# First attention's opening: V evacuation moved to the scalar engine, value bias added in the V extension, first score stack loaded in two head pairs, chunk schedule shifted

A Trainium2 kernel in raw Bass, reviewed for correctness before it was run.

## The reference

~~~python
import numpy as np
import jax
import jax.numpy as jnp
def _softmax(x, axis=-1):
    return jax.nn.softmax(x, axis=axis)
def _gelu(x):
    return jax.nn.gelu(x, approximate=True)
def _silu(x):
    return jax.nn.silu(x)
def _sigmoid(x):
    return jax.nn.sigmoid(x)
def _layernorm(x, axis=-1, eps=1e-05):
    m = jnp.mean(x, axis=axis, keepdims=True)
    v = jnp.var(x, axis=axis, keepdims=True)
    return (x - m) / jnp.sqrt(v + eps)
def _scatter_add(tgt, idx, src, axis=0):
    return tgt.at[idx].add(src)
def _segment_sum(src, seg, n):
    return jax.ops.segment_sum(src, seg, n)
kernel_name = 'mk_hybrid_d1_jaxref_r8_ef69be'
def setup_inputs(seed: int=0):
    np.random.seed(seed)
    _w = jnp.asarray
    def _L0_attn_a_setup():
        import jax, jax.numpy as jnp
        import numpy as np
        NUM_HEADS = 32
        HIDDEN = 256
        HEAD_DIM = HIDDEN // NUM_HEADS
        BATCH = 2
        SEQ = 256
        STD = 0.02
        def _split_heads(x):
            b, s, _ = x.shape
            return x.reshape(b, s, NUM_HEADS, HEAD_DIM).transpose(0, 2, 1, 3)
        key = jax.random.key(seed)
        ks = jax.random.split(key, 9)
        def w(k):
            return jax.random.normal(k, (HIDDEN, HIDDEN), dtype=jnp.float32) * STD
        return {'hidden_states': jax.random.normal(ks[0], (BATCH, SEQ, HIDDEN), dtype=jnp.float32), 'Wq': w(ks[1]), 'bq': jnp.zeros((HIDDEN,), jnp.float32), 'Wk': w(ks[2]), 'bk': jnp.zeros((HIDDEN,), jnp.float32), 'Wv': w(ks[3]), 'bv': jnp.zeros((HIDDEN,), jnp.float32), 'Wo': w(ks[4]), 'bo': jnp.zeros((HIDDEN,), jnp.float32)}
    _L0_attn_a_in = _L0_attn_a_setup()
    def _L0_attn_b_setup():
        import jax, jax.numpy as jnp
        import numpy as np
        B, L, D = (2, 256, 256)
        H, HK = (32, 8)
        HD = D // H
        W = 128
        key = jax.random.key(seed)
        ks = jax.random.split(key, 5)
        s = 1.0 / np.sqrt(D).astype(np.float32)
        return {'x': jax.random.normal(ks[0], (B, L, D), jnp.float32), 'wq': jax.random.normal(ks[1], (D, D), jnp.float32) * s, 'wk': jax.random.normal(ks[2], (D, HK * HD), jnp.float32) * s, 'wv': jax.random.normal(ks[3], (D, HK * HD), jnp.float32) * s, 'wo': jax.random.normal(ks[4], (D, D), jnp.float32) * s}
    _L0_attn_b_in = _L0_attn_b_setup()
    def _L0_ffn_setup():
        import jax, jax.numpy as jnp
        import numpy as np
        def _sparsify_2to4(h):
            B, S, I = h.shape
            g = h.reshape(B, S, I // 4, 4)
            a = jnp.abs(g)
            _, idx = jax.lax.top_k(a, 2)
            pos = jnp.arange(4)
            mask = (pos == idx[..., 0:1]) | (pos == idx[..., 1:2])
            return (g * mask.astype(g.dtype)).reshape(B, S, I)
        key = jax.random.key(seed)
        k1, k2, k3, k4 = jax.random.split(key, 4)
        B, S, H, I = (4, 256, 256, 1024)
        x = jax.random.normal(k1, (B, S, H), dtype=jnp.float32)
        w_gate = jax.random.normal(k2, (H, I), dtype=jnp.float32) / np.sqrt(H)
        w_up = jax.random.normal(k3, (H, I), dtype=jnp.float32) / np.sqrt(H)
        w_down = jax.random.normal(k4, (I, H), dtype=jnp.float32) / np.sqrt(I)
        return {'x': x, 'w_gate': w_gate, 'w_up': w_up, 'w_down': w_down}
    _L0_ffn_in = _L0_ffn_setup()
    _d = {'L0_attn_a_hidden_states': _L0_attn_a_in['hidden_states'], 'L0_attn_a_Wq': _L0_attn_a_in['Wq'], 'L0_attn_a_bq': _L0_attn_a_in['bq'], 'L0_attn_a_Wk': _L0_attn_a_in['Wk'], 'L0_attn_a_bk': _L0_attn_a_in['bk'], 'L0_attn_a_Wv': _L0_attn_a_in['Wv'], 'L0_attn_a_bv': _L0_attn_a_in['bv'], 'L0_attn_a_Wo': _L0_attn_a_in['Wo'], 'L0_attn_a_bo': _L0_attn_a_in['bo'], 'L0_attn_b_wq': _L0_attn_b_in['wq'], 'L0_attn_b_wk': _L0_attn_b_in['wk'], 'L0_attn_b_wv': _L0_attn_b_in['wv'], 'L0_attn_b_wo': _L0_attn_b_in['wo'], 'L0_ffn_w_gate': _L0_ffn_in['w_gate'], 'L0_ffn_w_up': _L0_ffn_in['w_up'], 'L0_ffn_w_down': _L0_ffn_in['w_down']}
    _x0 = _d['L0_attn_a_hidden_states']
    _d['L0_attn_a_hidden_states'] = jax.random.normal(jax.random.fold_in(jax.random.key(seed), 1), (2, 1024, 256), dtype=_x0.dtype)
    del _x0
    return _d
def reference(L0_attn_a_hidden_states, L0_attn_a_Wq, L0_attn_a_bq, L0_attn_a_Wk, L0_attn_a_bk, L0_attn_a_Wv, L0_attn_a_bv, L0_attn_a_Wo, L0_attn_a_bo, L0_attn_b_wq, L0_attn_b_wk, L0_attn_b_wv, L0_attn_b_wo, L0_ffn_w_gate, L0_ffn_w_up, L0_ffn_w_down):
    def _L0_attn_a_ref(hidden_states, Wq, bq, Wk, bk, Wv, bv, Wo, bo):
        import jax, jax.numpy as jnp
        import numpy as np
        NUM_HEADS = 32
        HIDDEN = 256
        HEAD_DIM = HIDDEN // NUM_HEADS
        BATCH = 2
        SEQ = 256
        STD = 0.02
        def _split_heads(x):
            b, s, _ = x.shape
            return x.reshape(b, s, NUM_HEADS, HEAD_DIM).transpose(0, 2, 1, 3)
        scale = 1.0 / jnp.sqrt(jnp.float32(HEAD_DIM))
        q = _split_heads(hidden_states @ Wq + bq)
        k = _split_heads(hidden_states @ Wk + bk)
        v = _split_heads(hidden_states @ Wv + bv)
        scores = jnp.einsum('bhqd,bhkd->bhqk', q, k) * scale
        probs = jax.nn.softmax(scores, axis=-1)
        ctx = jnp.einsum('bhqk,bhkd->bhqd', probs, v)
        b, h, s, d = ctx.shape
        ctx = ctx.transpose(0, 2, 1, 3).reshape(b, s, h * d)
        return ctx @ Wo + bo
    def _L0_attn_b_ref(x, wq, wk, wv, wo):
        import jax, jax.numpy as jnp
        import numpy as np
        B, L, D = (2, 256, 256)
        H, HK = (32, 8)
        HD = D // H
        W = 128
        Bb, Ll, Dm = x.shape
        n_rep = H // HK
        q = (x @ wq).reshape(Bb, Ll, H, HD).transpose(0, 2, 1, 3)
        k = jnp.repeat((x @ wk).reshape(Bb, Ll, HK, HD), n_rep, axis=2).transpose(0, 2, 1, 3)
        v = jnp.repeat((x @ wv).reshape(Bb, Ll, HK, HD), n_rep, axis=2).transpose(0, 2, 1, 3)
        scores = jnp.einsum('bhqd,bhkd->bhqk', q, k) / jnp.float32(np.sqrt(HD))
        i = jnp.arange(Ll)[:, None]
        j = jnp.arange(Ll)[None, :]
        amask = jnp.where((j >= i - W) & (j < i), jnp.float32(-10000000000.0), jnp.float32(0.0))
        attn = jax.nn.softmax(scores + amask[None, None, :, :], axis=-1)
        out = jnp.einsum('bhqk,bhkd->bqhd', attn, v).reshape(Bb, Ll, Dm)
        return out @ wo
    def _L0_ffn_ref(x, w_gate, w_up, w_down):
        import jax, jax.numpy as jnp
        import numpy as np
        def _sparsify_2to4(h):
            B, S, I = h.shape
            g = h.reshape(B, S, I // 4, 4)
            a = jnp.abs(g)
            _, idx = jax.lax.top_k(a, 2)
            pos = jnp.arange(4)
            mask = (pos == idx[..., 0:1]) | (pos == idx[..., 1:2])
            return (g * mask.astype(g.dtype)).reshape(B, S, I)
        h = jax.nn.silu(jnp.einsum('bsh,hi->bsi', x, w_gate)) * jnp.einsum('bsh,hi->bsi', x, w_up)
        h_sparse = _sparsify_2to4(h)
        return jnp.einsum('bsi,ih->bsh', h_sparse, w_down)
    x = L0_attn_a_hidden_states
    x = x + _L0_attn_a_ref(_layernorm(x, axis=-1), L0_attn_a_Wq, L0_attn_a_bq, L0_attn_a_Wk, L0_attn_a_bk, L0_attn_a_Wv, L0_attn_a_bv, L0_attn_a_Wo, L0_attn_a_bo)
    x = x + _L0_ffn_ref(_layernorm(x, axis=-1), L0_ffn_w_gate, L0_ffn_w_up, L0_ffn_w_down)
    x = x + _L0_attn_b_ref(_layernorm(x, axis=-1), L0_attn_b_wq, L0_attn_b_wk, L0_attn_b_wv, L0_attn_b_wo)
    x = x + _L0_ffn_ref(_layernorm(x, axis=-1), L0_ffn_w_gate, L0_ffn_w_up, L0_ffn_w_down)
    return x
_drawn_inputs = setup_inputs
def setup_inputs(seed=0):
    import zlib
    import numpy as np
    out = dict(_drawn_inputs(seed))
    spreads = {'L0_attn_a_bq': (0.0, 0.8),
     'L0_attn_a_bk': (0.0, 0.8),
     'L0_attn_a_bv': (0.0, 0.1),
     'L0_attn_a_bo': (0.0, 0.1)}
    factors = {'L0_attn_a_Wq': 8.0, 'L0_attn_a_Wk': 7.761, 'L0_attn_a_Wv': 4.059}
    for name, (base, spread) in spreads.items():
        noise = np.random.default_rng([zlib.crc32(name.encode()), seed]).standard_normal(out[name].shape)
        drawn = base * np.exp(spread * noise) if base else spread * noise
        out[name] = jnp.asarray(drawn.astype(out[name].dtype))
    for name, factor in factors.items():
        out[name] = (out[name] * factor).astype(out[name].dtype)
    return out
~~~

## The kernel before

This version passed the check below.

Parts that the change does not touch are left out, as marked.

~~~python
from contextlib import ExitStack
import concourse.bass as bass
from concourse import mybir
F32 = mybir.dt.float32
BF16 = mybir.dt.bfloat16
F32R = mybir.dt.float32r
ALU = mybir.AluOpType
ACT = mybir.ActivationFunctionType
AX = mybir.AxisListType
P = 128
BATCH, SEQ, D = 2, 1024, 256
TOKENS = BATCH * SEQ
TILES = TOKENS // P
BT = SEQ // P
DK = D // P
HEADS, HD = 32, 8
KV_HEADS = 8
WINDOW = 128
MASK = -10000000000.0
SCALE = 1.0 / float(HD) ** 0.5
EPS = 1e-5
INNER = 1024
BANK = 512
HALF = SEQ // BANK
GH = 4
GPB = HEADS // GH
GROUPS = BATCH * GPB
PARTS = 3
BLOCKS = 6
RUNS = ((0, 3), (3, 2), (5, 1))
ROWS = HD * BLOCKS
PAR = 64
UNITS = HALF * BT
CHUNKS = GH * BT
CPH = CHUNKS // HALF
LAG = 2
TILE_AT = 11
SHIFT = 3
TURN = 5
LEAD = CHUNKS - 2 * SHIFT
PRING = 4
CH = TOKENS // BANK
CT = BANK // P
BAND_AT = 7 * P
AREA = 23552
TWO_ONES = (1.0019378662109375, -1.0058441162109375)
VW = 32
# ... lines 48 to 55 left out
TAIL = 4
EVENTS = GH * UNITS + 2 * HALF
POOL_BANKS = (6, 0, 1, 7)
# ... lines 59 to 76 left out
TAIL_BANKS = (2, 3, 4, 5)
# ... lines 78 to 117 left out
BANK_OF, NEEDS = share_banks()
LAST_CTX = {BANK_OF["ctx", GROUPS - 1, qh] for qh in range(HALF)}
SPARE = tuple(b for b in sorted(POOL_BANKS, reverse=True) if b not in LAST_CTX)[:2]
SPARED = 1 + max(exp_event(0, GROUPS - 1, TAIL - 1, GH - 1, False), turn_event(0, GROUPS - 1, 1))
WEIGHT_STEPS = {(GROUPS - 3, 8): (2, 0), (GROUPS - 3, 9): (3, 0), (GROUPS - 3, 13): (2, 1), (GROUPS - 3, 15): (3, 1),
                (GROUPS - 2, 7): (0, 0), (GROUPS - 2, 8): (1, 0), (GROUPS - 2, 13): (0, 1), (GROUPS - 2, 15): (1, 1)}
MASKED_UNITS = [u for u in range(UNITS) if masked_blocks(u)]
MPG = len(MASKED_UNITS)
def hybrid_kernel(nc, x_in, wq_a, bq_a, wk_a, bk_a, wv_a, bv_a, wo_a, bo_a,
                  wq_b, wk_b, wv_b, wo_b, w_gate, w_up, w_down, out):
    ctx = ExitStack()
    with ctx:
        def sb(name, shape, dt=F32):
            return ctx.enter_context(nc.sbuf_tensor(name, shape, dt))
        def sem(name):
            return ctx.enter_context(nc.semaphore(name))
        def dram(name, shape, dt):
            return nc.dram_tensor(name, shape, dt, kind="Internal").ap()
# ... lines 136 to 152 left out
        ident = sb("ident", [P, P])
        ident_bf = sb("ident_bf", [P, P], BF16)
        wqkvo = [sb(f"wqkvo{i}", [P, DK, D]) for i in range(4)]
        wqo_b = [sb(f"wqo_b{i}", [P, DK, D]) for i in range(2)]
        wkv_b = [sb(f"wkv_b{i}", [P, DK, KV_HEADS * HD]) for i in range(2)]
        wu_hi = sb("wu_hi", [P, DK, INNER // P, P], F32R)
        wu_lo = sb("wu_lo", [P, DK, INNER // P, P], F32R)
        wd = sb("wd", [P, INNER // P, D])
        bqk = sb("bqk", [P, 2, DK])
        bv_rows = sb("bv_rows", [P, D])
        bo_rows = sb("bo_rows", [P, D])
        band = sb("band", [P, 15 * P])
        vsb_at = nc.sbuf_base
        vsb_a = sb("vsb_a", [P, GROUPS, BT, GH * HD])
        vsb_b = sb("vsb_b", [P, GROUPS, BT, HD])
        mneg = sb("mneg", [P, HALF, CPH])
        mres1 = sb("mres1", [P, HALF, CPH])
        mres2 = sb("mres2", [P, HALF, CPH])
        nought = sb("nought", [P, HALF, CPH])
# ... lines 172 to 233 left out
        CHUNK_BYTES = 4 * DK * BANK
# ... lines 235 to 243 left out
            return xn_b if k == 2 and c >= 2 else xn
        psum = ctx.enter_context(nc.psum_tensor("psum", [P, 8, BANK], F32))
        x_loaded = [sem(f"x_loaded{c}") for c in range(CH)]
        w_loaded = [sem("wa_loaded"), sem("wb_loaded")]
        wqk_loaded = sem("wqk_loaded")
        wf_loaded = sem("wf_loaded")
        bias_loaded = sem("bias_loaded")
        lead_stored = sem("lead_stored")
        stacks_stored = [sem(f"stacks_stored{i}") for i in range(10)]
        max_loaded = [sem(f"max_stack_loaded{i}") for i in range(2)]
        st_loaded = [sem(f"stack_loaded{i}") for i in range(2)]
        mrow_stored = sem("mrow_stored")
        mrow_loaded = sem("mrow_loaded")
        ctx_stored = sem("ctx_stored")
        sums_loaded = sem("sums_loaded")
        inv_stored = sem("inv_stored")
        ctx_loaded = [sem(f"ctx_loaded{i}") for i in range(2)]
        out_stored = sem("out_stored")
        const_ready = sem("const_ready")
# ... lines 263 to 280 left out
        QUARTERS = [
# ... lines 282 to 284 left out
        PCH = [2 * len(q) for q in QUARTERS]
        PBASE = [0, BATCH * PCH[0]]
        VCH = [BT // 2, 1]
        VBASE = [0, BATCH * VCH[0]]
        def v_bank(a, b, v):
            if a:
                return 7 if b else 4
            return 4 + v if b == 0 and v < V_EARLY else 6 + v % 2
        ORDER = [[(0, 0), (1, 0), (0, 1), (1, 1), (2, 0), (3, 0), (2, 1), (3, 1)],
# ... lines 294 to 304 left out
                return (4, 5)
            return (2, 3) if (k == 2 and c == 2) or (k % 2 and c == 0) else (6, 7)
        O_BANKS = [SPARE, (SPARE[0], BANK_OF["ctx", GROUPS - 1, 0]), (6, 7), (6, 7)]
        SD = 16 * len(RUNS)
        NQ = [len(q) for q in QUARTERS]
        QBASE = [0, BATCH * NQ[0]]
        w_a = [[wqkvo[0], wqkvo[1], wqkvo[2], wqkvo[3]], [wqo_b[0], wkv_b[0], wkv_b[1], wqo_b[1]]]
        STACK_DMAS = 64
        V_EARLY = 2
        V_CHUNKS = [(1, 5, CPH + 1, CPH + 3, CPH + 5, CPH + 7), (CPH + 3, CPH + 5, CPH + 7, CPH + 8)]
        V_TILES = BT // len(V_CHUNKS[1])
        P_CHUNKS = [range(0, CPH, 2), range(CPH + 2, CPH + 8, 2)]
        P_FIRST = [0, HALF + 1]
        def in_feed(a, g, c):
            return a == 1 and isinstance(g, int) and g == 0 and c < CPH
        def max_bank(a, g, c):
            return 6 if in_feed(a, g, c) else 2 + 2 * (c % 2)
        def turn_bank(a, g, qh):
            return 6 if in_feed(a, g, CPH * qh) else BANK_OF["turn", g, qh]
        SLOT = [0, 1, 2, 3, 0, 1, 2, 3] + [4, 5, 9, 6, 7, 8]
        def stored(slot, pairs):
# ... lines 326 to 330 left out
        def _(sp):
# ... lines 332 to 334 left out
                             x_in[b, half * BANK:(half + 1) * BANK].rearrange("(t p) d -> p t d", p=P)
                             ).then_inc(x_loaded[c], 16)
            load_x(0)
            for w, src in zip(wqkvo, (wq_a, wk_a)):
                sp.dma_start(w[:], src.rearrange("(k p) n -> p k n", p=P)).then_inc(wqk_loaded, 16)
            load_x(1)
            for i, src in enumerate((bq_a, bk_a)):
                sp.dma_start(bqk[:, i, :], src.rearrange("(m p) -> p m", p=P),
                             allow_slow_non_contiguous=True).then_inc(bias_loaded, 16)
            for dst, src in ((bv_rows, bv_a), (bo_rows, bo_a)):
                sp.dma_start(dst[:], src.rearrange("(o d) -> o d", o=1).to_broadcast((P, D))).then_inc(bias_loaded, 16)
            load_x(2)
            load_x(3)
            for w, src in zip(wqkvo[2:], (wv_a, wo_a)):
                sp.dma_start(w[:], src.rearrange("(k p) n -> p k n", p=P)).then_inc(w_loaded[0], 16)
            def load_weights_b():
                for w, src in zip((*wqo_b, *wkv_b), (wq_b, wo_b, wk_b, wv_b)):
                    sp.dma_start(w[:], src.rearrange("(k p) n -> p k n", p=P)).then_inc(w_loaded[1], 16)
            def load_dense_weights():
                for w, src in zip(w_raw, (w_gate, w_up)):
                    sp.dma_start(w, src.rearrange("(k p) n -> p k n", p=P)).then_inc(wf_loaded, 16)
                sp.dma_start(wd[:].rearrange("p (h r) n -> p h r n", h=2),
                             w_down.rearrange("(h p r) n -> p h r n", h=2, r=4)).then_inc(wf_loaded, 16)
            def store_rows(a, b, j, lo, hi, done):
                w, m, rows = QUARTERS[a][j]
                n = QBASE[a] + b * NQ[a] + j
                g0 = b * GPB + m * (P // HD // GH)
                for q_part, (blk, many) in enumerate(RUNS):
# ... lines 363 to 369 left out
                    else:
                        stacks = ((q_stacks, k_stacks), (q_stacks_b, None))[a][w]
                        dst = stacks[g0 + lo // (GH * HD):g0 + hi // (GH * HD), :, :, to, :].rearrange(
                            "g h d k t -> (g h d) k t")
                    sp.dma_start(dst, src).then_inc(done, 16)
            def split_whole(a, b, j):
                sp.wait_ge(lo_done, PBASE[a] + b * PCH[a] + ORDER[a].index((j, 1)) + 1)
            def store_stacks(a, b, quarters):
                for j in quarters:
# ... lines 379 to 390 left out
                    if a == 0 and b == 1 and j == 0:
                        for i in (0, 1):
                            sp.wait_ge(stacks_stored[SLOT[i]], SD)
                        load_max_stack(a, 1, 1)
            def store_first_stacks():
                for j in range(2):
                    split_whole(0, 0, j)
                    store_rows(0, 0, j, 0, GH * HD, lead_stored)
                sp.wait_ge(lead_stored, 2 * SD)
                load_max_stack(0, 0, 0)
                for j in range(2):
                    store_rows(0, 0, j, GH * HD, P, stacks_stored[SLOT[j]])
            def load_max_rows(a, g, buf):
                for row_half in range(2):
                    lo = PAR * row_half
                    qs = (q_stacks, q_stacks_b)[a]
                    sp.dma_start(q_max[lo:lo + ROWS, buf, :, :],
                                 qs[g].rearrange("a d k t -> (d k) a t")).then_inc(max_loaded[buf], 16)
                    keys = slice(row_half * BANK, (row_half + 1) * BANK)
                    if a == 0:
                        sp.dma_start(k_max[lo:lo + ROWS, buf, :, :],
                                     k_stacks[g, :, :, :, keys].rearrange(
                                         "a d k t -> (d k) a t")).then_inc(max_loaded[buf], 16)
                    else:
                        sp.dma_start(k_max_b[lo:lo + ROWS, buf, :],
                                     k_stacks_b[g, :, :, keys].rearrange("d k t -> (d k) t")
                                     ).then_inc(max_loaded[buf], 16)
            def load_st_rows(a, g, buf):
                for par in range(2):
# ... lines 420 to 423 left out
                    if a == 0:
                        sp.dma_start(k_st[lo:lo + ROWS, buf, :, :],
                                     k_stacks[g, par::2].rearrange("a d k t -> (d k) a t")).then_inc(st_loaded[buf], 16)
                    else:
                        sp.dma_start(k_st[lo:lo + ROWS, buf, 0, :],
                                     k_stacks_b[g].rearrange("d k t -> (d k) t")).then_inc(st_loaded[buf], 16)
            def load_max_stack(a, g, buf):
                if not isinstance(g, int) or g >= 2 or a:
                    sp.wait_ge(max_ready, CHUNKS * (GROUPS * a + g - 1))
# ... lines 433 to 450 left out
            def store_ctx(a, g, qh):
                sp.wait_ge(bank_freed, ctx_event(a, g, qh) + 1)
                sp.dma_start(ctx_rows[a][g, :, :, qh * BANK:(qh + 1) * BANK], ctx_sb[:, qh, :]).then_inc(ctx_stored, 16)
            def group(a, g, buf, first=False, ahead=2):
                if ahead >= 1:
                    load_st_stack(a, g + 1, 1 - buf)
# ... lines 457 to 467 left out
                else:
                    sp.wait_ge(max_ready, CHUNKS * GROUPS * (a + 1))
                    sp.wait_ge(inv_stored, 16 * (BATCH * a + 1))
                    for c in range(HALF):
                        load_inv(a, c)
# ... lines 473 to 483 left out
            def store_inverses(a, b):
                sp.wait_ge(isums_ready, BATCH * a + b + 1)
                sp.dma_start(inv_rows[a][b].rearrange("h (s c) -> h s c", c=2 * P),
                             isums[:, b, :]).then_inc(inv_stored, 16)
# ... lines 488 to 502 left out
            for a in range(2):
# ... lines 504 to 524 left out
                with sp.Fori(0, GPB // 2) as i:
                    group(a, 2 * i + 1, 1)
                    group(a, 2 * i + 2, 0)
                sp.wait_ge(ctx_stored, 16 * (HALF * (GROUPS * a + GPB) + 1))
                load_sums(a, 0)
                group(a, GPB + 1, 1)
# ... lines 531 to 542 left out
                store_inverses(a, 1)
                sp.wait_ge(inv_stored, 16 * BATCH * (a + 1))
                for c in (HALF, HALF + 1):
                    sp.wait_ge(o_ready, 8 * a + 2 * (c - 1))
# ... lines 547 to 555 left out
        def _(pe):
# ... lines 557 to 593 left out
            def project_v(a, b, v, tiles=None):
# ... lines 595 to 603 left out
                if n >= 2:
                    pe.wait_ge(v_done, n - 1)
                for t in tiles or range(per):
                    c, tok = divmod(b * SEQ + (v * per + t) * P, BANK)
                    for k in range(DK):
                        mm = pe.matmul(psum[:, v_bank(a, b, v), t * width:(t + 1) * width], xnT[:, c, k, tok:tok + P],
                                       w_a[a][2][:, k, :], start=(k == 0), stop=(k == DK - 1))
                if not tiles or tiles[-1] == per - 1:
                    mm.then_inc(v_ready, 1)
            def max_scores(a, g, buf, c):
                qh, head, qt = chunk_of(c)
                tile, n = qh * (BT // HALF) + qt, CHUNKS * (GROUPS * a + g) + c
                if c == 0:
                    pe.wait_ge(max_loaded[buf], loads(GROUPS * a + g, buf))
                    if in_feed(a, g, c):
                        pe.wait_ge(rest_done, PBASE[1] + PCH[1])
                if not isinstance(g, int) or n >= 2:
                    pe.wait_ge(max_used, n if in_feed(a, g, c) else n - 1)
                for half in (1, 0):
                    lo = PAR * half
                    mm = pe.matmul(psum[:, max_bank(a, g, c) + half, :],
                                   q_max[lo:lo + ROWS, buf, head, tile * P:(tile + 1) * P],
# ... lines 626 to 654 left out
            def times_v(a, g, buf, u, part, ahead):
                qh, kt = divmod(u, BT)
                if part == 0:
                    if a == 1 and u in MASKED_UNITS:
                        pe.wait_ge(masked, MPG * g + MASKED_UNITS.index(u) + 1)
                    else:
                        pe.wait_ge(bank_freed, exp_event(a, g, u, GH - 1, ahead) + 1)
                    if u == 0:
                        pe.wait_ge(vaug_ready, GROUPS * a + g + 1)
                    if kt == 0:
                        take_bank(a, "ctx", g, qh)
# ... lines 666 to 670 left out
                if part == 1:
                    mm.then_inc(pv_done, 1)
            def group(a, g, buf, first=False, ahead=True):
                for u in range(UNITS):
                    if u == TURN:
# ... lines 676 to 694 left out
            def project_tile(a, tile):
# ... lines 696 to 705 left out
                if c == 3 and t % 2 == 0:
                    pe.wait_ge(x_attended, 8 * a + 4 + pair + 1)
                for m in range(DK):
                    mm = pe.matmul(psum[:, O_BANKS[c][pair], t % 2 * D:(t % 2 + 1) * D],
# ... lines 710 to 716 left out
            def gate_up(f, c, h, leading=(), rows=range(4)):
# ... lines 718 to 721 left out
                def times_high(w_hi, w_lo, to, r):
                    for part in (w_hi, w_lo):
                        for k in range(DK):
                            pe.matmul(to, part[:, k, 4 * h + r, :], xd_hi[c][:, k, :],
                                      start=(part is w_hi and k == 0), stop=False)
                def times_low(w_hi, to, r, done):
                    for k in range(DK):
                        mm = pe.matmul(to, w_hi[:, k, 4 * h + r, :], xd_lo[c][:, k, :], start=False,
                                       stop=(k == DK - 1))
                    mm.then_inc(done, 1)
                for r in rows:
                    n = 32 * f + 8 * c + 4 * h + r
# ... lines 734 to 747 left out
                    if leading:
                        max_scores(1, 0, 0, leading[r])
            def down(f, c, first=0, last=INNER // P - 1, leading=()):
                half = INNER // P // 2
                pe.wait_ge(sparse_done, 8 * f + 2 * c + last // half + 1)
                if f == 0 and c == 2 and first == 0:
                    pe.wait_ge(v_done, VBASE[1] + VCH[1])
                if c == 1:
                    pe.wait_ge(xd_split, 2 * (4 * f + 3) + 2)
                for pair in range(2):
                    if c and first == 0:
                        pe.wait_ge(x_fed, 8 * f + 2 * (c - 1) + pair + 1)
                    for t in range(2):
                        tok = (2 * pair + t) * P
# ... lines 762 to 770 left out
            def attend(a):
# ... lines 772 to 777 left out
                for c in range(CPH * a, LEAD):
# ... lines 779 to 789 left out
                    if a == 0 and c == 1:
                        pe.wait_ge(v_done, V_EARLY)
                    if a == 0 and c == CPH + 3:
                        pe.wait_ge(rest_done, BATCH * PCH[a])
                        turn_max(a, 0, 0)
                    max_scores(a, 0, 0, c)
                pe.wait_ge(rest_done, PBASE[a] + BATCH * PCH[a])
                pe.wait_ge(v_done, VBASE[a] + BATCH * VCH[a])
                group(a, 0, 0, first=True)
                for i in range(0, (GROUPS - 2) // 2):
# ... lines 800 to 865 left out
        def _(act):
            def norm(k, c):
                n, lo = 4 * k + c, c % 2 * CT
                act.wait_ge(ln_mv, n + 1)
                if n == 0:
                    act.wait_ge(const_ready, 1)
                act.activation(std[:, lo:lo + CT], mv[:, lo:lo + CT, 1], ACT.Sqrt, bias=eps[:]).then_inc(ln_sd, 1)
            def copy_transposed(k, c):
                n = 4 * k + c
# ... lines 875 to 882 left out
            def high(a, b, i):
# ... lines 884 to 898 left out
                if a == 0:
                    act.activation(dst, psum[0:rows, proj_bank(a, b, i), :], ACT.Identity,
                                   bias=bqk[:, w, m:m + 1]).then_inc(hi_done, 1)
                else:
                    act.copy(dst, psum[0:rows, proj_bank(a, b, i), :]).then_inc(hi_done, 1)
            def middle(a, b, i):
                j, half = ORDER[a][i]
                w, m, rows = QUARTERS[a][j]
                n, s = PBASE[a] + b * PCH[a] + i, QBASE[a] + b * NQ[a] + j
                act.wait_ge(rest_done, n + 1)
                act.copy(parts[SLOT[s]][0:rows, 1, half * BANK:(half + 1) * BANK],
                         resid[a][n % 2][0:rows, :]).then_inc(mid_done, 1)
            def split_step(a, b, i):
                if i < PCH[a]:
                    high(a, b, i)
                if i:
                    middle(a, b, i - 1)
            def exps(a, g, u, ahead, like):
                G = GROUPS * a + g
                if not isinstance(g, int) or UNITS * G + u >= PRING:
                    act.wait_ge(pv_done, UNITS * G + u - PRING + 1)
                if in_tail(g, u):
                    for pair in range(GH // 2):
                        heads = slice(2 * pair, 2 * pair + 2)
                        act.wait_ge(st_ready, GH * (UNITS * G + u) + 2 * pair + 2)
                        act.activation(probs[:, u % PRING, heads, :].rearrange("p h t -> p (h t)"),
                                       psum[:, TAIL_BANKS[2 * pair]:TAIL_BANKS[2 * pair] + 2, :].rearrange(
# ... lines 926 to 932 left out
            def copy_turned(a, g, qh, like):
# ... lines 934 to 937 left out
                bank = psum[:, turn_bank(a, like, qh), :].bitcast(BF16)
                act.copy(mT[:, qh, :], bank[0:CPH * PARTS, 0:P]).then_inc(bank_freed, 1)
            def copy_ctx(a, g, qh, like):
                n = HALF * (GROUPS * a + g) + qh
                act.wait_ge(pv_done, UNITS * (GROUPS * a + g) + (qh + 1) * BT)
                if not isinstance(g, int) or n >= 2:
                    act.wait_ge(ctx_stored, 16 * (n - 1))
                act.copy(ctx_sb[:, qh, :], psum[:, BANK_OF["ctx", like, qh], :]).then_inc(bank_freed, 1)
            def group(a, g, like, first=False, ahead=True):
                for u in range(UNITS):
                    if u == LAG and not first:
# ... lines 949 to 960 left out
            def silu_and_size(f, c, h, turned=None):
                if c == 0 and h == 0:
                    act.wait_ge(ctx_stored, 16 * HALF * GROUPS * (f + 1))
                for r in range(5):
                    n = 32 * f + 8 * c + 4 * h + r
                    if r < 4:
                        act.wait_ge(gate_ready, n + 1)
                        if n >= 2:
                            act.wait_ge(hid_done, n - 1)
                        act.activation(gated[:, r % 2, :], psum[:, r % 2, :], ACT.Silu).then_inc(silu_done, 1)
                    if r == 4 and turned:
                        copy_transposed(*turned)
# ... lines 973 to 975 left out
                            act.wait_ge(wins_done, 3 * (8 * f + 2 * c + h))
                        act.activation(mag[:, r - 1, :], hid[:, c % 2, 4 * h + r - 1, :],
                                       ACT.Abs).then_inc(mag_done, 1)
            def stacks_out(a, quarters):
                n = QBASE[a] + BATCH * NQ[a]
                for i in sorted(SLOT[n - NQ[a] + j] for j in quarters):
                    act.wait_ge(stacks_stored[i], stored(i, n))
            def attend(a):
                if a == 0:
                    copy_turned(a, 0, 0, 0)
                    stacks_out(0, range(2))
                group(a, 0, 0, first=True)
                with act.Fori(0, (GROUPS - 2) // 2) as i:
                    group(a, 2 * i + 1, 1)
                    group(a, 2 * i + 2, 2)
                group(a, GROUPS - 1, GROUPS - 1, ahead=False)
                norm(2 * a + 1, 0)
                copy_ctx(a, GROUPS - 1, 1, GROUPS - 1)
            norm(0, 0)
            copy_transposed(0, 0)
            norm(0, 1)
            norm(0, 2)
            act.wait_ge(bias_loaded, 64)
            high(0, 0, 0)
            high(0, 0, 1)
            copy_transposed(0, 1)
            middle(0, 0, 0)
            split_step(0, 0, 2)
            split_step(0, 0, 3)
            middle(0, 0, 3)
            copy_transposed(0, 2)
            norm(0, 3)
            high(0, 0, 4)
            for i in range(5, PCH[0] + 1):
                split_step(0, 0, i)
            copy_transposed(0, 3)
            for i in range(PCH[0] + 1):
                split_step(0, 1, i)
            for a in range(2):
                attend(a)
                copy_transposed(2 * a + 1, 0)
                norm(2 * a + 1, 1)
                silu_and_size(a, 0, 0)
                copy_transposed(2 * a + 1, 1)
                silu_and_size(a, 0, 1)
                silu_and_size(a, 1, 0)
                norm(2 * a + 1, 2)
                norm(2 * a + 1, 3)
# ... lines 1024 to 1050 left out
        def _(dve):
# ... lines 1052 to 1084 left out
                for tp in range(2):
                    dve.wait_ge(ln_evac, 2 * (4 * k + c) + tp + 1)
                    cols = slice(2 * tp * P, (2 * tp + 2) * P)
                    dve.tensor_tensor(xd_lo[c][:, :, cols].rearrange("p d (t c) -> p d t c", t=2),
                                      psum[:, turned_banks(k, c)[tp], :].rearrange("p (t d c) -> p d t c", t=2, d=DK),
                                      xd_hi[c][:, :, cols].bitcast(F32).rearrange("p d (t c) -> p d t c", t=2),
                                      ALU.subtract).then_inc(xd_split, 1)
            def copy_v(a, b, v):
                dve.wait_ge(v_ready, VBASE[a] + b * VCH[a] + v + 1)
                bank = psum[:, v_bank(a, b, v), :]
                if a == 0:
                    dve.tensor_tensor(
                        vsb_a[:, b * GPB:(b + 1) * GPB, 2 * v:2 * v + 2, :].rearrange("p g k c -> p k g c"),
                        bank.rearrange("p (k g c) -> p k g c", k=2, g=GPB),
                        bv_rows[:].rearrange("p (o g c) -> p o g c", o=1, g=GPB).to_broadcast((P, 2, GPB, GH * HD)),
                        ALU.add).then_inc(v_done, 1)
                else:
                    dve.tensor_copy(
                        vsb_b[:, b * GPB:(b + 1) * GPB, :, :].rearrange("p g k c -> p k g c"),
                        bank.rearrange("p (k g c) -> p k g c", k=BT, g=GPB)).then_inc(v_done, 1)
            def rest(a, b, i):
                j, half = ORDER[a][i]
                w, m, rows = QUARTERS[a][j]
                n, s = PBASE[a] + b * PCH[a] + i, QBASE[a] + b * NQ[a] + j
                dve.wait_ge(hi_done, n + 1)
                hi = parts[SLOT[s]][0:rows, 0, half * BANK:(half + 1) * BANK]
                if n >= 2:
                    dve.wait_ge(lo_done, n - 1)
                if a == 0:
# ... lines 1114 to 1133 left out
            def maxima(a, g, c):
                qh, head, qt = chunk_of(c)
                r = c % CPH
                G = GROUPS * a + g
# ... lines 1138 to 1145 left out
                else:
# ... lines 1147 to 1150 left out
                    dve.tensor_tensor_reduce(band_out[:, c % 2, :], slot, band[:, at:at + SEQ], 1.0, -3.0e38,
                                             ALU.add, ALU.max, mneg[:, qh, col:col + 1]).then_inc(max_used, 1)
            def group(a, g):
                for c in range(CHUNKS):
                    maxima(a, g + 1, c)
            def invert_sums(a, b):
                dve.wait_ge(sums_loaded, 16 * (BATCH * a + b + 1))
                dve.reciprocal(isums[:, b, :], sums[:, b, :]).then_inc(isums_ready, 1)
            def divide_ctx(a, c):
                dve.wait_ge(ctx_loaded[c % 2], 64 * (2 * a + c // 2 + 1))
                dve.tensor_tensor(ctxn[:, c % 2], ctxn[:, c % 2], inv[:, c % 2], ALU.mult).then_inc(ctxn_ready, 1)
            def add_attention(a, c):
                for pair in range(2):
                    n = 2 * c + pair
                    dve.wait_ge(o_ready, 8 * a + n + 1)
                    xs = x[:, 2 * n:2 * n + 2, :].rearrange("p t d -> p (t d)")
                    dve.tensor_tensor(xs, psum[:, O_BANKS[c][pair], :], xs, ALU.add).then_inc(x_attended, 1)
            def gated_product(f, c, h, r):
                n = 4 * (8 * f + 2 * c + h) + r
# ... lines 1170 to 1231 left out
            def add_down(f, c, leading=()):
                for pair in range(2):
                    if leading:
                        maxima(1, 0, leading[2 * pair])
                    dve.wait_ge(down_ready, 8 * f + 2 * c + pair + 1)
                    xs = x[:, 4 * c + 2 * pair:4 * c + 2 * pair + 2, :]
                    dve.tensor_tensor(xs, psum[:, 4 + pair, :].rearrange("p (t d) -> p t d", t=2), xs,
                                      ALU.add).then_inc(x_fed, 1)
                    if leading[2 * pair + 1:]:
                        maxima(1, 0, leading[2 * pair + 1])
            def attend(a):
                for c in range(CPH * a, CHUNKS):
                    if a == 0 or c > CPH:
                        maxima(a, 0, c)
                    if c in P_CHUNKS[a] or c - 2 in P_CHUNKS[a]:
                        split_step(a, 1, P_FIRST[a] + (c - P_CHUNKS[a][0]) // 2)
                    if a and c == V_CHUNKS[a][-1]:
                        copy_v(a, 1, 0)
                    if a == 0 and c in V_CHUNKS[a]:
                        copy_v(a, *divmod(V_EARLY + V_CHUNKS[a].index(c), VCH[0]))
                group(a, 0)
                with dve.Fori(0, GPB // 2) as i:
                    group(a, 2 * i + 1)
                    group(a, 2 * i + 2)
                with dve.Fori(GPB // 2, (GROUPS - 2) // 2) as i:
                    group(a, 2 * i + 1)
                    group(a, 2 * i + 2)
                invert_sums(a, 0)
                divide_ctx(a, 0)
                divide_ctx(a, 1)
            norm(0, 0)
            norm(0, 1)
            norm(0, 2)
            dve.wait_ge(bias_loaded, 64)
            for i in range(4):
                split_step(0, 0, i)
            low(0, 0, 3)
            norm(0, 3)
            rest(0, 0, 4)
            for i in range(5, PCH[0] + 1):
                split_step(0, 0, i)
            for v in range(V_EARLY):
                copy_v(0, 0, v)
            for a in range(2):
                attend(a)
                if a == 0:
                    dve.wait_ge(x_biased, 1)
                add_attention(a, 0)
                norm(2 * a + 1, 0)
                residue(2 * a + 1, 0)
                add_attention(a, 1)
                norm(2 * a + 1, 1)
# ... lines 1284 to 1324 left out
        def _(pool):
# ... lines 1326 to 1333 left out
            def extend_v(a, g, buf):
                G = GROUPS * a + g
                if not isinstance(g, int) or g >= 2:
                    pool.wait_ge(pv_done, UNITS * (G - 1))
                if isinstance(g, int) and g < 2:
                    pool.wait_ge(v_done, VBASE[a] + (g + 1) * VCH[a])
                pool.wait_ge(vaug_set, a + 1)
                src = (vsb_a, vsb_b)[a][:, g]
                if a == 0:
                    src = src.rearrange("p k (h d) -> p k h d", d=HD)
                else:
                    src = src.rearrange("p k (h d) -> p k h d", h=1).to_broadcast((P, BT, GH, HD))
                pool.tensor_copy(vaug[:, buf, :, :, 0:HD], src).then_inc(vaug_ready, 1)
            def low(a, b, i):
                j, half = ORDER[a][i]
                w, m, rows = QUARTERS[a][j]
                n, s = PBASE[a] + b * PCH[a] + i, QBASE[a] + b * NQ[a] + j
                pool.wait_ge(mid_done, n + 1)
                pool.tensor_tensor(parts[SLOT[s]][0:rows, 2, half * BANK:(half + 1) * BANK],
                                  resid[a][n % 2][0:rows, :],
                                  parts[SLOT[s]][0:rows, 1, half * BANK:(half + 1) * BANK],
                                  ALU.subtract).then_inc(lo_done, 1)
            def split_max(a, g, qh):
                G = GROUPS * a + g
                n = HALF * G + qh
                pool.wait_ge(max_used, CHUNKS * G + CPH * (qh + 1))
                if not isinstance(g, int) or n >= 2:
                    pool.wait_ge(mT_ready, n - 1)
                def view(t):
                    return t[:, qh, :].rearrange("p (a i) -> p a i", a=2)
                s0 = 1 + 4 * n
                pool.tensor_tensor(mparts[:, qh, :, 0, :], view(mneg), view(nought), ALU.add).then_inc(split_done, 1)
                pool.wait_ge(split_done, s0 + 1)
                pool.tensor_tensor(view(mres1), view(mneg), mparts[:, qh, :, 0, :],
                                   ALU.subtract).then_inc(split_done, 1)
                pool.wait_ge(split_done, s0 + 2)
                pool.tensor_tensor(mparts[:, qh, :, 1, :], view(mres1), view(nought), ALU.add).then_inc(split_done, 1)
                pool.wait_ge(split_done, s0 + 3)
                pool.tensor_tensor(view(mres2), view(mres1), mparts[:, qh, :, 1, :],
                                   ALU.subtract).then_inc(split_done, 1)
                pool.wait_ge(split_done, s0 + 4)
                pool.tensor_tensor(mparts[:, qh, :, 2, :], view(mres2), view(nought), ALU.add).then_inc(mparts_ready, 1)
            def mask_probs(a, g, u, ahead):
                pool.wait_ge(bank_freed, exp_event(a, g, u, GH - 1, ahead) + 1)
# ... lines 1378 to 1387 left out
            def split_weight(n, step):
# ... lines 1389 to 1392 left out
                if step == 0:
                    pool.wait_ge(wf_loaded, 48)
                    if i == 0:
                        pool.wait_ge(vaug_ready, GROUPS)
                    pool.tensor_copy(hi, whole).then_inc((gate_high, up_high)[i], 1)
                else:
# ... lines 1399 to 1420 left out
            for a in range(2):
# ... lines 1422 to 1425 left out
                if a == 1:
                    for i in range(HALF):
                        low(a, 1, i)
                    split_max(a, 0, 0)
                    for i in range(HALF, PCH[a]):
                        low(a, 1, i)
                if a == 0:
                    for i in range(PCH[a]):
                        low(a, 1, i)
                extend_v(a, 0, 0)
                if a == 0:
                    split_max(a, 0, 0)
                    pool.wait_ge(bias_loaded, 64)
                    pool.wait_ge(ln_xn, BATCH * BT)
                    pool.tensor_tensor(x[:], x[:], bo_rows[:].rearrange("p (o d) -> p o d", o=1).to_broadcast(
                        (P, TILES, D)), ALU.add).then_inc(x_biased, 1)
                group(a, 0, 0)
                if a == 0:
                    make_band()
                with pool.Fori(0, (GROUPS - 4) // 2) as i:
                    group(a, 2 * i + 1, 1)
                    group(a, 2 * i + 2, 0)
# ... lines 1448 to 1450 left out
_INS = ["L0_attn_a_hidden_states", "L0_attn_a_Wq", "L0_attn_a_bq", "L0_attn_a_Wk", "L0_attn_a_bk", "L0_attn_a_Wv",
        "L0_attn_a_bv", "L0_attn_a_Wo", "L0_attn_a_bo", "L0_attn_b_wq", "L0_attn_b_wk", "L0_attn_b_wv",
        "L0_attn_b_wo", "L0_ffn_w_gate", "L0_ffn_w_up", "L0_ffn_w_down"]
_OUTS = [((2, 1024, 256), "float32")]
def kernel(**inputs):
# ... lines 1456 to 1461 left out
    for name in _INS:
        a = _np.ascontiguousarray(inputs[name])
        arrays[f"in_{name}_dram"] = a
        args.append(nc.dram_tensor(f"in_{name}_dram", a.shape, _mybir.dt.from_np(a.dtype), kind="ExternalInput").ap())
    for i, (shape, dtype) in enumerate(_OUTS):
        dt = _mybir.dt.from_np(_np.dtype(dtype))
        args.append(nc.dram_tensor(f"out_{i}_dram", shape, dt, kind="ExternalOutput").ap())
# ... lines 1469 to 1472 left out
~~~

## The change

The change relieves the vector engine at the start of the first attention. The scalar engine now copies the projected V tiles out of PSUM without bias, and the Pool engine adds the value bias when it builds `vaug`; the bias rows are stored once per batch so that a group number indexes them directly. The first group's score operands are loaded as two pairs of heads, so the maximum pass can start once heads 0 and 1 have arrived. The first attention's projection chunks move to odd positions, and its first two V chunks from 1 and 5 to 3 and 7, to suit the new division of work.

~~~diff
--- before.py
+++ after.py
@@ -158,9 +158,9 @@
         wu_hi = sb("wu_hi", [P, DK, INNER // P, P], F32R)
         wu_lo = sb("wu_lo", [P, DK, INNER // P, P], F32R)
         wd = sb("wd", [P, INNER // P, D])
         bqk = sb("bqk", [P, 2, DK])
-        bv_rows = sb("bv_rows", [P, D])
+        bv_rows = sb("bv_rows", [P, BATCH, D])
         bo_rows = sb("bo_rows", [P, D])
         band = sb("band", [P, 15 * P])
         vsb_at = nc.sbuf_base
         vsb_a = sb("vsb_a", [P, GROUPS, BT, GH * HD])
@@ -249,8 +249,9 @@
         wf_loaded = sem("wf_loaded")
         bias_loaded = sem("bias_loaded")
         lead_stored = sem("lead_stored")
         stacks_stored = [sem(f"stacks_stored{i}") for i in range(10)]
+        first_heads = sem("first_heads")
         max_loaded = [sem(f"max_stack_loaded{i}") for i in range(2)]
         st_loaded = [sem(f"stack_loaded{i}") for i in range(2)]
         mrow_stored = sem("mrow_stored")
         mrow_loaded = sem("mrow_loaded")
@@ -310,11 +311,11 @@
         QBASE = [0, BATCH * NQ[0]]
         w_a = [[wqkvo[0], wqkvo[1], wqkvo[2], wqkvo[3]], [wqo_b[0], wkv_b[0], wkv_b[1], wqo_b[1]]]
         STACK_DMAS = 64
         V_EARLY = 2
-        V_CHUNKS = [(1, 5, CPH + 1, CPH + 3, CPH + 5, CPH + 7), (CPH + 3, CPH + 5, CPH + 7, CPH + 8)]
+        V_CHUNKS = [(3, 7, CPH + 1, CPH + 3, CPH + 5, CPH + 7), (CPH + 3, CPH + 5, CPH + 7, CPH + 8)]
         V_TILES = BT // len(V_CHUNKS[1])
-        P_CHUNKS = [range(0, CPH, 2), range(CPH + 2, CPH + 8, 2)]
+        P_CHUNKS = [range(1, CPH + 1, 2), range(CPH + 2, CPH + 8, 2)]
         P_FIRST = [0, HALF + 1]
         def in_feed(a, g, c):
             return a == 1 and isinstance(g, int) and g == 0 and c < CPH
         def max_bank(a, g, c):
@@ -340,10 +341,10 @@
             load_x(1)
             for i, src in enumerate((bq_a, bk_a)):
                 sp.dma_start(bqk[:, i, :], src.rearrange("(m p) -> p m", p=P),
                              allow_slow_non_contiguous=True).then_inc(bias_loaded, 16)
-            for dst, src in ((bv_rows, bv_a), (bo_rows, bo_a)):
-                sp.dma_start(dst[:], src.rearrange("(o d) -> o d", o=1).to_broadcast((P, D))).then_inc(bias_loaded, 16)
+            for dst, src in (*((bv_rows[:, b], bv_a) for b in range(BATCH)), (bo_rows[:], bo_a)):
+                sp.dma_start(dst, src.rearrange("(o d) -> o d", o=1).to_broadcast((P, D))).then_inc(bias_loaded, 16)
             load_x(2)
             load_x(3)
             for w, src in zip(wqkvo[2:], (wv_a, wo_a)):
                 sp.dma_start(w[:], src.rearrange("(k p) n -> p k n", p=P)).then_inc(w_loaded[0], 16)
@@ -396,9 +397,17 @@
                 for j in range(2):
                     split_whole(0, 0, j)
                     store_rows(0, 0, j, 0, GH * HD, lead_stored)
                 sp.wait_ge(lead_stored, 2 * SD)
-                load_max_stack(0, 0, 0)
+                for pair, done in enumerate((first_heads, max_loaded[0])):
+                    heads = slice(GH // 2 * pair, GH // 2 * (pair + 1))
+                    for row_half in range(2):
+                        lo = PAR * row_half
+                        sp.dma_start(q_max[lo:lo + ROWS, 0, heads, :],
+                                     q_stacks[0, heads].rearrange("a d k t -> (d k) a t")).then_inc(done, 16)
+                        sp.dma_start(k_max[lo:lo + ROWS, 0, heads, :],
+                                     k_stacks[0, heads, :, :, row_half * BANK:(row_half + 1) * BANK].rearrange(
+                                         "a d k t -> (d k) a t")).then_inc(done, 16)
                 for j in range(2):
                     store_rows(0, 0, j, GH * HD, P, stacks_stored[SLOT[j]])
             def load_max_rows(a, g, buf):
                 for row_half in range(2):
@@ -612,9 +621,11 @@
                     mm.then_inc(v_ready, 1)
             def max_scores(a, g, buf, c):
                 qh, head, qt = chunk_of(c)
                 tile, n = qh * (BT // HALF) + qt, CHUNKS * (GROUPS * a + g) + c
-                if c == 0:
+                if a == 0 and isinstance(g, int) and g == 0 and c == 0:
+                    pe.wait_ge(first_heads, 64)
+                elif c == (GH // 2 * (BT // HALF) if a == 0 and isinstance(g, int) and g == 0 else 0):
                     pe.wait_ge(max_loaded[buf], loads(GROUPS * a + g, buf))
                     if in_feed(a, g, c):
                         pe.wait_ge(rest_done, PBASE[1] + PCH[1])
                 if not isinstance(g, int) or n >= 2:
@@ -907,8 +918,15 @@
                 n, s = PBASE[a] + b * PCH[a] + i, QBASE[a] + b * NQ[a] + j
                 act.wait_ge(rest_done, n + 1)
                 act.copy(parts[SLOT[s]][0:rows, 1, half * BANK:(half + 1) * BANK],
                          resid[a][n % 2][0:rows, :]).then_inc(mid_done, 1)
+            def take_v(b, v):
+                act.wait_ge(v_ready, b * VCH[0] + v + 1)
+                act.copy(vsb_a[:, b * GPB:(b + 1) * GPB, 2 * v:2 * v + 2, :].rearrange("p g k c -> p k g c"),
+                         psum[:, v_bank(0, b, v), :].rearrange("p (k g c) -> p k g c", k=2, g=GPB)).then_inc(v_done, 1)
+            def take_late_v(first, last):
+                for v in range(first, last):
+                    take_v(*divmod(V_EARLY + v, VCH[0]))
             def split_step(a, b, i):
                 if i < PCH[a]:
                     high(a, b, i)
                 if i:
@@ -981,9 +999,11 @@
                 for i in sorted(SLOT[n - NQ[a] + j] for j in quarters):
                     act.wait_ge(stacks_stored[i], stored(i, n))
             def attend(a):
                 if a == 0:
+                    take_late_v(2, 4)
                     copy_turned(a, 0, 0, 0)
+                    take_late_v(4, 6)
                     stacks_out(0, range(2))
                 group(a, 0, 0, first=True)
                 with act.Fori(0, (GROUPS - 2) // 2) as i:
                     group(a, 2 * i + 1, 1)
@@ -994,9 +1014,9 @@
             norm(0, 0)
             copy_transposed(0, 0)
             norm(0, 1)
             norm(0, 2)
-            act.wait_ge(bias_loaded, 64)
+            act.wait_ge(bias_loaded, 80)
             high(0, 0, 0)
             high(0, 0, 1)
             copy_transposed(0, 1)
             middle(0, 0, 0)
@@ -1008,10 +1028,14 @@
             high(0, 0, 4)
             for i in range(5, PCH[0] + 1):
                 split_step(0, 0, i)
             copy_transposed(0, 3)
+            for v in range(V_EARLY):
+                take_v(0, v)
             for i in range(PCH[0] + 1):
                 split_step(0, 1, i)
+                if i in (1, 3):
+                    take_late_v(i // 2, i // 2 + 1)
             for a in range(2):
                 attend(a)
                 copy_transposed(2 * a + 1, 0)
                 norm(2 * a + 1, 1)
@@ -1090,19 +1114,11 @@
                                       xd_hi[c][:, :, cols].bitcast(F32).rearrange("p d (t c) -> p d t c", t=2),
                                       ALU.subtract).then_inc(xd_split, 1)
             def copy_v(a, b, v):
                 dve.wait_ge(v_ready, VBASE[a] + b * VCH[a] + v + 1)
-                bank = psum[:, v_bank(a, b, v), :]
-                if a == 0:
-                    dve.tensor_tensor(
-                        vsb_a[:, b * GPB:(b + 1) * GPB, 2 * v:2 * v + 2, :].rearrange("p g k c -> p k g c"),
-                        bank.rearrange("p (k g c) -> p k g c", k=2, g=GPB),
-                        bv_rows[:].rearrange("p (o g c) -> p o g c", o=1, g=GPB).to_broadcast((P, 2, GPB, GH * HD)),
-                        ALU.add).then_inc(v_done, 1)
-                else:
-                    dve.tensor_copy(
-                        vsb_b[:, b * GPB:(b + 1) * GPB, :, :].rearrange("p g k c -> p k g c"),
-                        bank.rearrange("p (k g c) -> p k g c", k=BT, g=GPB)).then_inc(v_done, 1)
+                dve.tensor_copy(
+                    vsb_b[:, b * GPB:(b + 1) * GPB, :, :].rearrange("p g k c -> p k g c"),
+                    psum[:, v_bank(a, b, v), :].rearrange("p (k g c) -> p k g c", k=BT, g=GPB)).then_inc(v_done, 1)
             def rest(a, b, i):
                 j, half = ORDER[a][i]
                 w, m, rows = QUARTERS[a][j]
                 n, s = PBASE[a] + b * PCH[a] + i, QBASE[a] + b * NQ[a] + j
@@ -1246,10 +1262,8 @@
                     if c in P_CHUNKS[a] or c - 2 in P_CHUNKS[a]:
                         split_step(a, 1, P_FIRST[a] + (c - P_CHUNKS[a][0]) // 2)
                     if a and c == V_CHUNKS[a][-1]:
                         copy_v(a, 1, 0)
-                    if a == 0 and c in V_CHUNKS[a]:
-                        copy_v(a, *divmod(V_EARLY + V_CHUNKS[a].index(c), VCH[0]))
                 group(a, 0)
                 with dve.Fori(0, GPB // 2) as i:
                     group(a, 2 * i + 1)
                     group(a, 2 * i + 2)
@@ -1261,18 +1275,16 @@
                 divide_ctx(a, 1)
             norm(0, 0)
             norm(0, 1)
             norm(0, 2)
-            dve.wait_ge(bias_loaded, 64)
+            dve.wait_ge(bias_loaded, 80)
             for i in range(4):
                 split_step(0, 0, i)
             low(0, 0, 3)
             norm(0, 3)
             rest(0, 0, 4)
             for i in range(5, PCH[0] + 1):
                 split_step(0, 0, i)
-            for v in range(V_EARLY):
-                copy_v(0, 0, v)
             for a in range(2):
                 attend(a)
                 if a == 0:
                     dve.wait_ge(x_biased, 1)
@@ -1342,9 +1354,14 @@
                 if a == 0:
                     src = src.rearrange("p k (h d) -> p k h d", d=HD)
                 else:
                     src = src.rearrange("p k (h d) -> p k h d", h=1).to_broadcast((P, BT, GH, HD))
-                pool.tensor_copy(vaug[:, buf, :, :, 0:HD], src).then_inc(vaug_ready, 1)
+                if a == 0:
+                    bias = bv_rows[:].rearrange("p b (g c) -> p (b g) c", g=GPB)[:, g].rearrange(
+                        "p (o h d) -> p o h d", o=1, h=GH).to_broadcast((P, BT, GH, HD))
+                    pool.tensor_tensor(vaug[:, buf, :, :, 0:HD], src, bias, ALU.add).then_inc(vaug_ready, 1)
+                else:
+                    pool.tensor_copy(vaug[:, buf, :, :, 0:HD], src).then_inc(vaug_ready, 1)
             def low(a, b, i):
                 j, half = ORDER[a][i]
                 w, m, rows = QUARTERS[a][j]
                 n, s = PBASE[a] + b * PCH[a] + i, QBASE[a] + b * NQ[a] + j
@@ -1431,12 +1448,14 @@
                         low(a, 1, i)
                 if a == 0:
                     for i in range(PCH[a]):
                         low(a, 1, i)
+                if a == 0:
+                    pool.wait_ge(bias_loaded, 80)
                 extend_v(a, 0, 0)
                 if a == 0:
                     split_max(a, 0, 0)
-                    pool.wait_ge(bias_loaded, 64)
+                    pool.wait_ge(bias_loaded, 80)
                     pool.wait_ge(ln_xn, BATCH * BT)
                     pool.tensor_tensor(x[:], x[:], bo_rows[:].rearrange("p (o d) -> p o d", o=1).to_broadcast(
                         (P, TILES, D)), ALU.add).then_inc(x_biased, 1)
                 group(a, 0, 0)
~~~

## The check

The check is the build for the chip, then a run in the instruction-level simulator with its race detector on. The run must end, and the outputs must be finite and agree with the reference within bounds. The ways it can end:

A. it passes
B. a data race: two accesses to the same memory (SBUF, PSUM or DRAM) that nothing orders, a PSUM bank conflict among them
C. a semaphore race: a wait that different increments can meet, or an increment or clear that is not ordered with a wait and can change what the wait sees
D. deadlock or hang: instructions wait on each other for ever, whether the build finds the cycle, the simulator stops, or the run times out
E. NaN or inf turns up in an output or on the way
F. wrong values: finite, but they differ from the reference by more than the check allows
G. a read of memory that was never written or still holds another tile's data, or an access out of bounds
H. the build refuses the kernel: no space, an operand or instruction that the hardware rules do not allow, or a check of the builder such as low-precision accumulation
I. the chip stops the program with an error

## The review, before the run

**`v_done` and the V banks (highest risk).** The eight increments of attention a move from DVE to ACT: 2 early, 1 after step 1, 1 after step 3, then `take_late_v(2, 4)` and `take_late_v(4, 6)`. That makes 8 = BATCH·VCH[0], in the order n = 0..7.
- DVE still makes increments 9 and 10. It waits for `v_ready` 9, which PE raises only after its own `v_done` ≥ 8 wait, so the two incrementing engines are ordered.
- Bank reuse keeps `pe.wait_ge(v_done, n - 1)`: tile 4 reuses bank 6 after tile 2, and tile 6 after tile 4.
- Banks 4 and 5 are rewritten by chunk 1 only after `v_done` ≥ V_EARLY.
- ACT has passed `middle(0, 0, 7)`, hence `rest_done` ≥ 8, before `take_v`. The old implication that batch 0's projections are drained still holds.

**Deadlock, walked by chunk.** PE projects step i at chunk 2i+1 and V at 3, 7, 17, 19, 21, 23.
- ACT's first late copy needs PE chunk 3. PE gets there with `max_used` from chunk 0, which is earlier.
- The second needs chunk 7. DVE's `rest` for steps 2 and 3 needs `high` 2 and 3, which ACT issues before that copy. Pool's lows 0 and 1, which those rests need, follow middles 0 and 1, also earlier.
- Pool's `extend_v(0, 0, 0)` needs `v_done` 4, met by step 3. `split_max` and PE's turn at chunk 19 then follow.
- V tiles 6 and 7 need `v_done` 5 and 6, which `take_late_v(2, 4)` supplies before `copy_turned`. The last two copies follow the turn, and PE's wait for 8 comes after chunk 25. No cycle found.
- `copy_transposed(0, 3)` now precedes the early V copies. This would hang only if that transpose came after PE's chunk 1 wait or waited on `v_done`. The hidden PE order decides this; the explicit wait at chunk 1 suggests no earlier one.

**DVE schedule.** `range(1, CPH + 1, 2)` gives steps 0..7 at chunks 1..15 and step 8 at 17, the same nine steps. The `rest_done` ≥ 16 wait at chunk 19 is met by chunk 15.

**Split stack load.** `first_heads` receives 4 × 16 = 64 and is waited at 64. `max_loaded[0]` still receives 4 × 16 = 64, so `loads` stays right. PE waits for it at chunk 2·4 = 8. With four query tiles per head, chunks 0..7 touch heads 0 and 1 only, disjoint in bytes from the second pair. This assumes `chunk_of`, not shown, runs head-major. The next load of buffer 0 waits for `max_ready` 32, so the increments cannot mix. Other groups and attention b keep the chunk 0 wait.

**Bias.** Five DMAs × 16 = 80, and the visible waits on ACT, DVE and Pool all become 80. Pool waits before its first `extend_v`. `bv_rows` as `p (b g) c` has strides 256 and 32 with eight groups, so it merges to 16 groups of 32 and matches `vsb_a[:, g]`. A loop-variable index on an access pattern is already used on `qs[g]`.

**Operands.** Pool's `tensor_tensor` has three free dimensions, as the removed DVE add had, and reads only SBUF. ACT reads PSUM and writes fp32 SBUF, which the Trainium skill's PSUM page permits.

**Numerics.** An exact copy followed by one fp32 add, rounded on the write to `vaug`, equals the old order. The bias is added once, and the columns from HD on are untouched.

**Space.** `bv_rows` grows by 1 KiB per partition. The kernel overlays buffers by address (`vsb_at`, `AREA`), so headroom is unknown. The overlay base moves with the allocation, and `bv_rows` lies below it, so its longer life is safe there.

**Least trust:** ACT's new place in the opening handshake with PE (hidden transpose and V order), then the extra SBUF kilobyte.

Chances: A 0.72, B 0.05, C 0.03, D 0.08, E 0.01, F 0.02, G 0.02, H 0.06, I 0.01.

Forecast: A.

## The result

The version passed the check. It also gave the right result on a Trainium2 chip.

## Which parts matter

Each of these was run through the same check:

- the change without its part at lines 314 to 400 (from `V_CHUNKS = [(1, 5, CPH + 1, CPH + 3, CPH + 5, CPH + 7), (CPH + 3, CPH `) of the kernel before: was refused by the build ("AssertionError: in_.size() = 32768, out.size() = 65536 in_.shape = (128, 256), out.shape = (128, 2, 256) /   line 1480, in kernel: hybrid_kernel(nc, *args) /   line 331, in hybrid_kernel: @block.sync")
- the change without its part at lines 998 to 1104 (from `act.wait_ge(bias_loaded, 64)`) of the kernel before: deadlocked ("DeadlockException: Deadlock detected! / simulate(): machine quiescent with 28 timeline(s) still parked — deadlock: /   core 0 I-112: parked on SemWait { wait: SyncWait { sync_type: semaphore, id: 152, ant_name: Some("lo_done"), wait_mode: sem_ge_imm, wait_value: Some(11), wait_reg: None }, receive_overhead_ns: 0 }")
- the change without its part at lines 1346 to 1438 (from `pool.tensor_copy(vaug[:, buf, :, :, 0:HD], src).then_inc(vaug_ready, 1`) of the kernel before: gave wrong values ("output 0 (2, 1024, 256): relative error 6.062e-02 (under 2e-2 is asked for); farthest at (1, 66, 126): -1.4759643077850342 for -0.9048654437065125")

## Why

**V bytes and `v_done`.** ACT writes `vsb_a` and then increments. Pool reads it behind `pool.wait_ge(v_done, VBASE[a] + (g + 1) * VCH[a])`. That is 4 for group 0 and 8 for group 1, and Pool's order covers the later groups.
- ACT supplies 2 early, 1 after step 1, 1 after step 3, then 2 and 2 in `attend`, which makes 8.
- DVE adds increments 9 and 10 for the second attention's V. They come only after PE's wait for `VBASE[a] + BATCH * VCH[a]` = 8 in the first, so the two incrementing engines cannot mix.
- Late tiles alternate banks 6 and 7. Tile n waits for `v_done` ≥ n − 1, so the bank's previous V tile has been copied out.

**The opening handshake.** The run without lines 998 to 1104 lacked four of ACT's eight copies, the two early ones and the two between batch 1's steps, and it deadlocked. Read from the code:
- Waiter: PE, at chunk 1 of its first loop, at `pe.wait_ge(v_done, V_EARLY)`, for 2.
- Holder: the two early `take_v` calls, which that run lacks. The only increments left for the first attention are in ACT's `attend(0)`. The first of them waits for `v_ready` 5, and the chunk table places late V tiles at chunk 3 and after.
- So PE waits for increments that ACT can make only after PE has moved on. The tool reports a wait for `lo_done` 11. `split_whole(0, 1, 0)` asks for 0 + 8 + 2 + 1 = 11, which fits batch 1's splits stopping before their third low. The message names no engine.

In the full version the early copies stand before batch 1's steps. The check and the chip run both ended, so the hidden PE order agrees with ACT's.

**Bias.** `vsb_a` now holds V without bias, and `pool.tensor_tensor(vaug[:, buf, :, :, 0:HD], src, bias, ALU.add)` adds it once. Without lines 1346 to 1438 the outputs had relative error 6.062e-02 against 2e-2: V then lacks its bias. View `p (b g) c` has 16 entries of 32 columns, so group g of either batch finds its own slice; the pass supports this.

The run without lines 314 to 400 was refused because the old DMA sends 32768 elements into a `bv_rows` of 65536. The tile and its loads must change together. There are five DMAs now, so `bias_loaded` ends at 80 and the waits rose with it. By itself, a wait left at 64 does not show that all five loads are complete. The runs without lines 998 to 1104 and 1346 to 1438 left ACT's and Pool's waits at 64, but neither failure shows this.

**Split load.** `first_heads` gets 4 × 16 = 64 and PE waits for 64. `max_loaded[0]` also gets 64, and PE waits for it at chunk 2 · 4 = 8. This needs chunks 0 to 7 to use heads 0 and 1 only. `chunk_of` is left out, but a read of heads not yet loaded would have been unordered against the DMA, and the race detector was on. Other groups keep the wait at chunk 0, because the `elif` compares with 0 for them.

**Chunk shift.** `range(1, CPH + 1, 2)` still gives DVE steps 0 to 8, at chunks 1 to 17. Step 7 falls at chunk 15, before PE's `rest_done` wait at chunk 19.

**Not settled.** No run isolates the split load, the chunk shift or the 64-to-80 waits. The refused build stopped before the first two could matter, and the other two runs each left a wait at 64 beside a larger omission. No timing is shown, so nothing says whether the version is faster.

## On a chip

The version also gave the right result on a Trainium2 chip, which closes the question of values for that run. The Trainium skill's PSUM page says that two engines on one bank and quadrant at the same time raise an error and may corrupt data, even near the edge of the overlap without an error, so ACT's new PSUM reads rest on the `v_ready` and `v_done` waits rather than on one clean run. How often the chip run was repeated is not shown.

## The review in hindsight

The forecast was right. The step that decided it was counting `v_done` producer by producer: 8 from ACT, then 9 and 10 from DVE, "so the two incrementing engines are ordered". The walk by chunk then placed each late copy behind work that was already free to run.

The place trusted least, ACT's opening handshake with PE, is the one where a part left out gave the deadlock. The review also named the chunk 1 wait as its hinge. "The bias is added once" matches the run that lost the bias; no run tested the count of 80 by itself.

One inference was thin: "`bv_rows` lies below it, so its longer life is safe there" rests on `vsb_at = nc.sbuf_base` standing after `bv_rows`, while the overlay code itself is left out. The review said openly that `chunk_of` and the headroom were not shown; the build and the pass bear both out.

## What to carry to other kernels

When an evacuation moves to another engine, recount its semaphore over all producers and walk the new engine's code order against the consumer's first wait: here the run that lacked four of the copies before `attend` deadlocked. When an addend moves to a later stage, check that it is applied exactly once and that the new stage waits for its data. When a tile gains a dimension, change its loads with it and recount the semaphore those loads share. The Trainium skill's DMA page says an intermediate semaphore value does not tell which bytes have landed, so a wait left at the old total proves nothing about the last load.
